# A change to a kernel

A Trainium2 kernel in raw Bass. Each change is traced through the code before it is run; then its result is given, and at the end why.

## The inputs

From the reference program:

~~~python
kernel_name = 'mk_gnn_preln_d2_gnn_r32_5f2463'
~~~

The reference program's inputs, by name, type and shape:

~~~text
x: float32 [3125, 128]
src: int32 [103125]
dst: int32 [103125]
edge_weight: float32 [103125]
L0_gnn_W_S_w: float32 [128, 128]
L0_gnn_W_S_b: float32 [128]
L0_gnn_W_N_w: float32 [128, 128]
L0_gnn_W_N_b: float32 [128]
L1_gnn_Wq: float32 [128, 128]
L1_gnn_bq: float32 [128]
L1_gnn_Wk: float32 [128, 128]
L1_gnn_bk: float32 [128]
L1_gnn_Wv: float32 [128, 128]
L1_gnn_bv: float32 [128]
L1_gnn_Ws: float32 [128, 128]
L1_gnn_bs: float32 [128]
~~~

## The kernel

This version passes the check below. Parts that the changes do not touch are left out, as marked.

~~~python
from contextlib import ExitStack
import numpy as np
import concourse.bass as bass
from concourse import mybir
ALU = mybir.AluOpType
ACT = mybir.ActivationFunctionType
AX = mybir.AxisListType.X
F32 = mybir.dt.float32
BF16 = mybir.dt.bfloat16
I32 = mybir.dt.int32
P = 128
N = 3125
D = 128
E = 103125
NT = -(-N // P)
NP = NT * P
# ... lines 17 to 27 left out
QN = 32
# ... lines 29 to 31 left out
KEYS = 2 * NT
# ... lines 33 to 36 left out
assert EC * P == EP and NQ % 2 == 0 and GP * KEYS <= 512 and 2 * SLOTS == P
BIG = 2.0 ** 100
SMALL = 2.0 ** 60
HC = 5
NC = NT // HC
CW = HC * P
CA = 3 * P
# ... lines 44 to 54 stand in the diff
FH = FD // 2
def build_gnn(nc, x, dst, dst_next, dst_rows, samples, src, edge_weight, ids, consts, slow_iota,
              ws_t, wn_t, wq, wk, wv, wskip, b_s, b_n, bq, bk, bv, b_skip, out):
    outer = ExitStack()
    with outer:
        def sem(name):
            return outer.enter_context(nc.semaphore(name))
        def sb(stack, name, shape, dt=F32):
            return stack.enter_context(nc.sbuf_tensor(name, shape, dt))
        records = nc.dram_tensor("records", (EP + TAIL, REC), BF16).ap()
        gt = nc.dram_tensor("gt", (NT, P, NT, P), F32).ap()
        wt = nc.dram_tensor("wt", (NT, P, NT, P), F32).ap()
        bank = [outer.enter_context(nc.psum_tensor(f"bank{i}", [P, 2, 512], F32)) for i in range(4)]
        def ps(i):
# ... lines 69 to 75 stand in the diff
        bcol = sb(outer, "bcol", [P, 4])
        brow = sb(outer, "brow", [P, 3, D])
        ident = sb(outer, "ident", [P, P])
        ident_b = sb(outer, "ident_b", [P, P], BF16)
        ones = sb(outer, "ones", [P, P])
        mean = sb(outer, "mean", [P, NT])
        rstd = sb(outer, "rstd", [P, NT])
        flag = sb(outer, "flag", [1, 1], I32)
# ... lines 84 to 89 stand in the diff
            sem(n) for n in ("s_samp", "s_dst", "s_src", "s_w", "s_const", "s_x", "s_wts"))
        v_step = sem("v_step")
        s_ewx = sem("s_ewx")
# ... lines 93 to 103 left out
        s_init = sem("s_init")
# ... lines 105 to 108 left out
        s_tp = sem("s_tp")
        s_hT = sem("s_hT")
        s_hn = sem("s_hn")
# ... lines 112 to 118 stand in the diff
        s1 = ExitStack()
        win_stack = ExitStack()
        xt = sb(win_stack, "xt", [P, FIELDS, NB * P], BF16)
# ... lines 122 to 177 left out
        fs_load, fs_exp, fs_cvt, fs_num, fs_oh, fs_used, fs_mm, fs_ev, fs_st, fs_free = (
            sem(n) for n in ("fs_load", "fs_exp", "fs_cvt", "fs_num", "fs_oh", "fs_used", "fs_mm", "fs_ev", "fs_st", "fs_free"))
        s3 = ExitStack()
        wload = sb(s3, "wload", [P, NL, LB, CW])
        wsb = sb(s3, "wsb", [P, 5, CW])
        s3.close()
        wl = [sem(f"wl{k}") for k in range(NL)]
        turned = sem("turned")
        wevac_a = sem("wevac_a")
        wevac_v = sem("wevac_v")
        l0_mm = sem("l0_mm")
        agg_ready = sem("agg_ready")
        agg_out = sem("agg_out")
# ... lines 191 to 215 stand in the diff
            return win4[:, :, 0:SLOTS, cell].rearrange("p (b s) e -> p b s e", s=2)
        @block.sync
        def _(sp):
            sp.dma_start(samp_i[:], samples.to_broadcast([P, NCH])).then_inc(s_samp, 16)
# ... lines 220 to 227 left out
            sp.dma_start(xs[:, 0:NT - 1, :], x[0:full, :].rearrange("(t p) f -> p t f", p=P)).then_inc(s_x, 16)
            sp.dma_start(xs[0:N - full, NT - 1, :], x[full:N, :]).then_inc(s_x, 16)
            for i, w in enumerate((ws_t, wn_t, wq, wk, wv, wskip)):
                sp.dma_start(wts[:, i, :], w).then_inc(s_wts, 16)
            for i, b in enumerate((b_s, bq, bk)):
                sp.dma_start(bcol[:, i:i + 1], b.rearrange("(p a) -> p a", a=1)).then_inc(s_wts, 16)
            for i, b in enumerate((b_n, bv, b_skip)):
                sp.dma_start(brow[:, i, :], b.rearrange("(a f) -> a f", a=1).to_broadcast([P, D])).then_inc(s_wts, 16)
            sp.wait_ge(s_rec, 1)
            sp.dma_start(records[0:EP, :].rearrange("(p c) f -> p c f", p=P), rec[:]).then_inc(s_recst, 16)
# ... lines 238 to 245 stand in the diff
            end_stage(sp, 1)
            with sp.If(slow):
# ... lines 248 to 252 left out
                with sp.Fori(0, NF) as c:
                    with sp.Fori(0, NT) as h:
                        sp.wait_ge(fs_ev, (c * NT + h) * 4 + 8)
                        for table, k in ((gt, 0), (wt, 1)):
# ... lines 257 to 260 left out
                        sp.sem_inc(fs_free, 1)
# ... lines 262 to 274 left out
            end_stage(sp, 2)
            with sp.Fori(0, NC) as c:
                first_tile = sp.snap(c * HC)
                for k in range(NL):
                    sp.wait_ge(turned, c * NT + LB * (k + 1))
                    sp.dma_start(
                        wload[:, k, :, :],
# ... lines 282 to 309 stand in the diff
            pool.memset(ones[:], 1.0).then_inc(s_init, 1)
# ... lines 311 to 316 stand in the diff
                pool.indirect_dma_start(chunk[:, k, :], None, dst_rows,
                                        bass.IndirectOffsetOnAxis(first_i[:, k:k + 1], 0)).then_inc(s_chunk, 16)
            pool.wait_ge(s_start, 1)
            pool.wait_ge(s_recst, 32)
            for k in range(NW):
                pool.indirect_dma_start(win[:, k, :], None, records,
                                        bass.IndirectOffsetOnAxis(start_i[:, k:k + 1], 0)).then_inc(s_win, 16)
# ... lines 324 to 326 left out
            end_stage(pool, 1)
            with pool.If(slow):
                pass
            with pool.Else():
                with pool.Fori(0, NQ // 2) as i:
                    for u in range(2):
                        pool.wait_ge(onehot, (i * 2 + u) * 4 + 2)
                        pool.tensor_tensor(oh_key[:, u, 3, :, :], oh_key[:, u, 0, :, :],
                                           xt[:, F_W + 2:F_W + 3, bass.ds((i * 2 + u) * QN, QN)].to_broadcast([P, KEYS, QN]),
# ... lines 336 to 356 stand in the diff
                for n, (a, k) in enumerate(TG):
                    act.wait_ge(s_tp, first_count + n + 1)
                    nc.scalar.activation(hT[:, a * P:(a + k) * P], ps(n % 2)[:, 0:k * P], ACT.Relu).then_inc(s_hT, 1)
            relu_turned(0)
            for b in range(NB):
                act.wait_ge(s_xt, b + 1)
                nc.scalar.copy(xt[:, :, b * P:(b + 1) * P],
# ... lines 364 to 367 left out
            end_stage(act, 1)
            with act.If(slow):
                act.wait_ge(fs_load, 64)
                nc.scalar.activation(f_w[:], f_w[:], ACT.Exp, scale=-1.0).then_inc(fs_exp, 1)
                with act.Fori(0, NF) as c:
                    with act.Fori(0, NT) as h:
                        act.wait_ge(fs_mm, c * NT + h + 1)
                        act.wait_ge(fs_free, c * NT + h + 1)
                        for a in range(2):
                            nc.scalar.activation(f_g[:, 0, a * FH:(a + 1) * FH], ps(a)[:, 0:FH], ACT.Identity,
                                                 bias=-SMALL, scale=BIG).then_inc(fs_ev, 1)
                            nc.scalar.copy(f_g[:, 1, a * FH:(a + 1) * FH], ps(2 + a)[:, 0:FH]).then_inc(fs_ev, 1)
            with act.Else():
                def evacuate(i, v):
                    if not (isinstance(i, int) and i == 0):
                        act.wait_ge(st[v], i * 32)
                    for u in range(2):
                        for g in range(NG):
                            act.wait_ge(groups, 2 * NG + ((i * 2 + v) * 2 + u) * NG + g + 1)
                            def place(buf):
                                half = buf[:, v, :, u * 2 * QN:(u + 1) * 2 * QN].rearrange("p h (s n) -> p n s h", s=2)
# ... lines 389 to 391 left out
                            nc.scalar.activation(place(gst), pairs(g % 2), ACT.Identity, bias=-SMALL,
                                                 scale=BIG).then_inc(evacs, 1)
# ... lines 394 to 401 left out
            with act.Fori(0, NC) as c:
                for b in range(NT):
                    act.wait_ge(turned, NT + c * NT + b + 1)
                    act.wait_ge(l0_mm, c * NT + b + 1)
                    nc.scalar.copy(wsb[:, b % 5, CA:CW], ps(2 * (b % 2) + 1)[:, 0:CW - CA]).then_inc(wevac_a, 1)
                act.wait_ge(agg_ready, c + 1)
                nc.scalar.activation(kT[:, bass.ds(c * CW, CA)], ps(4)[:, 0:CA], ACT.Relu,
                                     bias=bcol[:, 0:1]).then_inc(agg_out, 1)
                nc.scalar.activation(kT[:, bass.ds(c * CW + CA, CW - CA)], ps(5)[:, 0:CW - CA], ACT.Relu,
                                     bias=bcol[:, 0:1]).then_inc(agg_out, 1)
            act.wait_ge(s_var, 2)
            nc.scalar.activation(rstd[:], rstd[:], ACT.Sqrt, bias=eps_col[:, 0:1], scale=1.0 / D).then_inc(s_std, 1)
            relu_turned(len(TG))
            act.wait_ge(s_qb, 1)
            for n, (a, k) in enumerate(TG):
                act.wait_ge(s_kq, 2 * n + 1)
                nc.scalar.activation(kT[:, a * P:(a + k) * P], ps(2)[:, 0:k * P], ACT.Identity,
                                     bias=bcol[:, 2:3]).then_inc(s_kqev, 1)
                act.wait_ge(s_kq, 2 * n + 2)
# ... lines 421 to 450 stand in the diff
            def step(ins):
                ins.then_inc(v_step, 1)
# ... lines 453 to 458 left out
            for k in range(NW):
                step(V.tensor_scalar(junk[:, k % 2, 0:NCH], samp_f[:], nid[:, k:k + 1], 0.0, ALU.is_lt, ALU.add,
                                     accum_out=cnt[:, k:k + 1]))
# ... lines 462 to 468 stand in the diff
            dve.wait_ge(s_src, 16)
            step(V.tensor_scalar(t_i[:], src_i[:], P - 1, None, ALU.bitwise_and))
            step(V.tensor_copy(rec[:, :, R_LO], t_i[:]))
            step(V.tensor_scalar(t_i[:], src_i[:], 7, None, ALU.arith_shift_right))
            step(V.tensor_scalar(rec[:, :, R_HI], t_i[:], 1.0, None, ALU.add))
            dve.wait_ge(s_ewx, 1)
            step(V.tensor_copy(rec[:, :, R_W], w_in[:]))
            step(V.tensor_tensor(t_f[:], w_in[:], rec[:, :, R_W], ALU.subtract))
            step(V.tensor_copy(rec[:, :, R_W + 1], t_f[:]))
            step(V.tensor_tensor(t_f[:], t_f[:], rec[:, :, R_W + 1], ALU.subtract))
            V.tensor_copy(rec[:, :, R_W + 2], t_f[:]).then_inc(s_rec, 1)
            def layernorm(k):
# ... lines 481 to 484 left out
                V.tensor_reduce(rstd[:], qt3, AX, ALU.add).then_inc(s_var, 1)
                dve.wait_ge(s_std, k)
                step(V.reciprocal(mean[:], rstd[:]))
                V.tensor_tensor(kt3, kt3, mean[:].unsqueeze(2).to_broadcast([P, NT, D]), ALU.mult).then_inc(s_xn, 1)
# ... lines 489 to 495 left out
            for k in range(NW):
                step(V.tensor_scalar(junk[:, k % 2, 0:CHUNK], chunk_f[:, k, :], nid[:, k:k + 1], 0.0, ALU.is_lt, ALU.add,
                                     accum_out=cnt2[:, k:k + 1]))
            step(V.scalar_tensor_tensor(out=start_f[:], in0=first[:], scalar=float(CHUNK), in1=cnt2[:],
                                        op0=ALU.mult, op1=ALU.add))
            V.tensor_copy(start_i[:], start_f[:]).then_inc(s_start, 1)
            V.tensor_copy(lo_tab[:], ctab[:, 0:P].unsqueeze(2).to_broadcast([P, P, QN])).then_inc(s_tab, 1)
            V.tensor_copy(key_tab[:], ctab[:, 2 * P:2 * P + KEYS].unsqueeze(2).to_broadcast([P, KEYS, QN])).then_inc(s_tab, 1)
# ... lines 504 to 510 stand in the diff
                                 ALU.is_equal))
            step(V.tensor_tensor(over[:], win32[:, :, SLOTS, 0], nid[:], ALU.is_equal))
            step(V.tensor_reduce(bad[:, 1:2], over[:], AX, ALU.add))
            V.tensor_reduce(badsum[:], bad[:], AX, ALU.add).then_inc(s_bad, 1)
            V.tensor_tensor(xin_field(F_KEY), win_field(R_HI), valid[:].rearrange("p (b s) e -> p b s e", s=2),
                            ALU.mult).then_inc(s_xin, 1)
# ... lines 517 to 547 left out
            with dve.Else():
                with dve.Fori(0, NQ // 2) as i:
                    for u in range(2):
# ... lines 551 to 557 left out
                        for w in range(2):
                            V.tensor_tensor(oh_key[:, u, 1 + w, :, :], oh_key[:, u, 0, :, :], along(F_W + w, KEYS),
                                            ALU.mult).then_inc(onehot, 1)
            end_stage(dve, 2)
            with dve.Fori(0, NC) as c:
                for b in range(NT):
                    dve.wait_ge(turned, NT + c * NT + b + 1)
                    dve.wait_ge(l0_mm, c * NT + b + 1)
                    V.tensor_copy(wsb[:, b % 5, 0:CA], ps(2 * (b % 2))[:, 0:CA]).then_inc(wevac_v, 1)
            for n, (a, k) in enumerate(TG):
                dve.wait_ge(s_r0, n + 1)
                V.tensor_tensor(xs[:, a:a + k, :], xs[:, a:a + k, :],
                                ps(6 + n % 2)[:, 0:k * D].rearrange("p (t f) -> p t f", f=D), ALU.add).then_inc(s_x1, 1)
            dve.wait_ge(s_x1, len(TG))
            step(V.tensor_scalar(bcol[:, 3:4], bcol[:, 1:2], float(D) ** -0.5, None, ALU.mult))
            layernorm(2)
# ... lines 574 to 659 stand in the diff
            def turn_rows(first_count, src3, done, banks, free):
                for n, (a, k) in enumerate(TG):
                    if n >= 2:
                        pe.wait_ge(free, first_count + n - 1)
                    for j in range(k):
                        ins = T.transpose(ps(banks + n % 2)[:, j * P:(j + 1) * P], src3[:, a + j, :], ident[:])
                    ins.then_inc(done, 1)
# ... lines 667 to 669 left out
            for n, (a, k) in enumerate(TG):
# ... lines 671 to 673 left out
                for j in range(k):
                    ins = T.matmul(ps(2 + n % 2)[:, j * D:(j + 1) * D], hT[:, (a + j) * P:(a + j + 1) * P], wts[:, WN_, :],
# ... lines 676 to 682 stand in the diff
                if b >= 2:
                    pe.wait_ge(s_xtev, b - 1)
                for f in range(FIELDS):
                    ins = T.transpose(ps(4 + b % 2).bitcast(BF16)[:, f * P:(f + 1) * P], xin[:, b, f, :], ident_b[:])
                ins.then_inc(s_xt, 1)
            pe.wait_ge(s_flag, 1)
            slow = pe.value_load(flag[0:1, 0:1], min_val=0, max_val=1)
            end_stage(pe, 1)
            with pe.If(slow):
                def edge_column(first, tiles_before=None):
                    pe.wait_ge(fs_oh, 3)
                    pe.sem_clear(fs_oh)
                    if first:
                        pe.wait_ge(fs_ev, tiles_before * 4 + 4)
                    for k in range(2):
                        for a in range(2):
                            ins = T.matmul(ps(2 * k + a)[:, 0:FH], f_oh[:], f_od[:, k, a * FH:(a + 1) * FH], start=first,
# ... lines 700 to 707 left out
            with pe.Else():
                with pe.Fori(0, NQ // 2) as i:
                    for u in range(2):
# ... lines 711 to 713 left out
                        for g in range(NG):
                            pe.wait_ge(evacs, (q * NG + g) * 2 + 2)
                            for j in range(GP):
# ... lines 717 to 721 left out
                                ins = T.matmul(ps(g % 2)[:, j * KEYS:(j + 1) * KEYS], lo, oh_key[:, u, 0, :, p],
                                               start=True, stop=True)
                            ins.then_inc(groups, 1)
            end_stage(pe, 2)
            with pe.Fori(0, NC) as c:
                def turn(b):
# ... lines 728 to 730 left out
                    for s in (wevac_a, wevac_v):
                        pe.wait_ge(s, c * NT + max(b, 1))
                    for h in range(HC):
                        to = ps(2 * (b % 2))[:, h * P:(h + 1) * P] if h < 3 else ps(2 * (b % 2) + 1)[:, (h - 3) * P:(h - 2) * P]
                        ins = T.transpose(to, wload[:, k, b % LB, h * P:(h + 1) * P], ident[:])
                    ins.then_inc(turned, 1)
# ... lines 737 to 744 stand in the diff
                    if b + 1 < NT:
                        turn(b + 1)
                    if b == 0:
                        pe.wait_ge(agg_out, c * 2 + 2)
                    product(b)
                T.matmul(ps(4)[:, 0:CA], wts[:, WS_, :], hT[:, bass.ds(c * CW, CA)], start=False, stop=True)
                T.matmul(ps(5)[:, 0:CW - CA], wts[:, WS_, :], hT[:, bass.ds(c * CW + CA, CW - CA)], start=False,
                         stop=True).then_inc(agg_ready, 1)
            pe.wait_ge(agg_out, 2 + 2 * NC)
# ... lines 754 to 756 left out
            pe.wait_ge(s_hT, 2 * len(TG))
            for n, (a, k) in enumerate(TG):
                if n >= 1:
                    pe.wait_ge(s_kqev, 2 * n - 1)
                T.matmul(ps(2)[:, 0:k * P], wts[:, WK_, :], hT[:, a * P:(a + k) * P], start=True, stop=True).then_inc(s_kq, 1)
                if n >= 1:
                    pe.wait_ge(s_kqev, 2 * n)
                T.matmul(ps(3)[:, 0:k * P], wts[:, WQ_, :], hT[:, a * P:(a + k) * P], start=True, stop=True).then_inc(s_kq, 1)
                if n >= 2:
                    pe.wait_ge(s_vev, n - 1)
                for j in range(k):
# ... lines 768 to 832 stand in the diff
           L1_gnn_Wk, L1_gnn_bk, L1_gnn_Wv, L1_gnn_bv, L1_gnn_Ws, L1_gnn_bs):
    import concourse.bacc as bacc
# ... lines 835 to 865 left out
    res = run_bass_kernel_spmd(nc, [{f"in_{k}": v for k, v in arrays.items()}], core_ids=[0])
    return res.results[0]["out_0"]
~~~

## The check

Each version is built for the chip and then run in the instruction-level simulator with its race detector on. The run must end, and the outputs must be finite and agree with the reference within bounds. A version can fail by a data race, a semaphore race, a deadlock, NaN or inf, wrong values, a read of memory that it has not written, or a refusal by the build. The simulator fills memory that was never written with NaN and refuses most reads of bytes that still belong to an earlier tile.

## Change 1, to the kernel above

~~~diff
--- before.py
+++ after.py
@@ -44,11 +44,13 @@
 LB = 5
 NL = NT // LB
 assert NC * HC == NT and NL * LB == NT
-SB = 320
-NS = NP // SB
-SG = -(-NT // 2)
-assert NS * SB == NP and 2 * SB == 5 * P and NS % 2 == 0
-MT = [(0, P), (P, P), (2 * P, SB - 2 * P)]
+SG = [(0, 7), (7, 6), (13, 6), (19, 6)]
+NSG = len(SG)
+RING = 4
+LOOP_FROM, LOOPS = 3, (NT - 4) // RING
+LOOP_TO = LOOP_FROM + LOOPS * RING
+STEPS = NT + 3
+assert sum(n for _, n in SG) == NT and NSG % 2 == 0 and LOOP_TO < NT
 TG = [(a, min(4, NT - a)) for a in range(0, NT, 4)]
 FD = 640
 NF = NP // FD
@@ -69,7 +71,7 @@
             return bank[i // 2][:, i % 2, :]
         xs = sb(outer, "xs", [P, NT, D])
         hT = sb(outer, "hT", [P, NP])
-        hv = sb(outer, "hv", [P, NT, D])
+        hv = sb(outer, "hv", [P, NT, D + 1])
         kT = sb(outer, "kT", [P, NP])
         qT = sb(outer, "qT", [P, NP])
         wts = sb(outer, "wts", [P, 6, D])
@@ -84,6 +86,7 @@
         eps_col = sb(outer, "eps_col", [P, 1])
         WS_, WN_, WQ_, WK_, WV_, WX_ = range(6)
         kt3 = kT[:].rearrange("p (t f) -> p t f", t=NT)
+        hT3 = hT[:].rearrange("p (t f) -> p t f", t=NT)
         qt3 = qT[:].rearrange("p (t f) -> p t f", t=NT)
         stage_end = sem("stage_end")
         s_samp, s_dst, s_src, s_w, s_const, s_x, s_wts = (
@@ -112,7 +115,8 @@
         s_hnev = sem("s_hnev")
         s_xt = sem("s_xt")
         s_xtev = sem("s_xtev")
-        stage = [0]
+        s_skip = sem("s_skip")
+        s_skipev = sem("s_skipev")
         def end_stage(eng, k):
             eng.drain().then_inc(stage_end, 1)
             eng.wait_ge(stage_end, 5 * k)
@@ -191,25 +195,29 @@
         s_r0, s_x1, s_kq, s_kqev, s_v, s_vev, s_qb = (
             sem(n) for n in ("s_r0", "s_x1", "s_kq", "s_kqev", "s_v", "s_vev", "s_qb"))
         s4 = ExitStack()
-        gl_sb = sb(s4, "gl_sb", [P, 2, NT, SB])
-        sm = sb(s4, "sm", [P, 2, NT, SB])
-        mx = sb(s4, "mx", [P, SB])
-        mcol = sb(s4, "mcol", [P, 3])
-        diag = sb(s4, "diag", [P, 3, P])
-        mbc = sb(s4, "mbc", [P, 2, SB])
+        gl_sb = sb(s4, "gl_sb", [P, RING, NT * P])
+        sm = sb(s4, "sm", [P, RING, NT * P])
+        mx = sb(s4, "mx", [P, P])
+        mcol = sb(s4, "mcol", [P, 1])
+        diag = sb(s4, "diag", [P, P])
+        mbc = sb(s4, "mbc", [P, 2, P])
+        rden = sb(s4, "rden", [P, 2, 1])
+        pre = sb(s4, "pre", [P, 2, D])
+        neg = sb(s4, "neg", [P, 2, D])
+        res = sb(s4, "res", [P, 2, D])
         s4.close()
-        s5 = ExitStack()
-        fin = sb(s5, "fin", [P, len(TG), 3, 4 * D])
-        s5.close()
-        gl = [sem("gl0"), sem("gl1")]
+        gl = [sem(f"gl{k}") for k in range(RING)]
         s_ready, masked, mx_ready, mt_ready, m_ready, dg_ready, mb_ready, mbc_ready = (
             sem(n) for n in ("s_ready", "masked", "mx_ready", "mt_ready", "m_ready", "dg_ready", "mb_ready", "mbc_ready"))
-        sub_done, exp_done, p_done, num_ready, denp_ready, den_ready, rd_ready, out_done = (
-            sem(n) for n in ("sub_done", "exp_done", "p_done", "num_ready", "denp_ready", "den_ready", "rd_ready", "out_done"))
-        f_mm, f_ev, f_exp, f_fin, f_st = (sem(n) for n in ("f_mm", "f_ev", "f_exp", "f_fin", "f_st"))
-        denp = mx
-        rden = diag[:].rearrange("p a b -> p (a b)")[:, 0:SB]
+        sub_done, exp_done, p_done, num_ready, rd_ready, pre_ready = (
+            sem(n) for n in ("sub_done", "exp_done", "p_done", "num_ready", "rd_ready", "pre_ready"))
+        neg_ready, pos_step, elu_exp, out_ready, out_st = (
+            sem(n) for n in ("neg_ready", "pos_step", "elu_exp", "out_ready", "out_st"))
         block = outer.enter_context(nc.Block())
+        def score_bank(g):
+            return bank[g % 2][:].rearrange("p a b -> p (a b)")
+        def live(t):
+            return not isinstance(t, int) or 0 <= t < NT
         def xin_field(f):
             return xin[:, :, f, :].rearrange("p b (s e) -> p b s e", s=2)
         def win_field(cell):
@@ -238,8 +246,9 @@
             sp.dma_start(records[EP:EP + TAIL, :], rpad[:].bitcast(BF16)).then_inc(s_recst, 16)
             sp.wait_ge(s_recst, 32)
             for s, n in ((groups, 2 * NG), (evacs, 4), (turned, NT), (l0_mm, 5), (masked, 2),
-                         (wevac_a, 1), (wevac_v, 1), (agg_out, 2), (num_ready, 1), (out_done, 1),
-                         (sub_done, SG), (p_done, 2 * SG), (fs_used, 1), (fs_ev, 4), (fs_free, 1)):
+                         (wevac_a, 1), (wevac_v, 1), (agg_out, 2), (num_ready, RING), (mbc_ready, 1),
+                         (sub_done, 2 * NSG), (p_done, RING * NSG), (pre_ready, 2), (out_ready, 2),
+                         (out_st, 32), (fs_used, 1), (fs_ev, 4), (fs_free, 1)):
                 sp.sem_inc(s, n)
             sp.wait_ge(s_flag, 1)
             slow = sp.value_load(flag[0:1, 0:1], min_val=0, max_val=1)
@@ -282,28 +291,26 @@
                         wt[LB * k:LB * (k + 1), :, bass.ds(first_tile, HC), :].rearrange("b p h n -> p b (h n)"),
                     ).then_inc(wl[k], 16)
             end_stage(sp, 3)
-            half = P // 2
-            pieces = (((0, 0, P), (1, 0, P), (2, 0, half)), ((2, half, half), (3, 0, P), (4, 0, P)))
-            def load_g(i, u):
-                tiles = [sp.snap(i * 5 + b) for b, _, _ in pieces[u]]
-                sp.wait_ge(p_done, (i * 2 + u + 1) * SG)
-                at = 0
-                for tile, (_, n0, n) in zip(tiles, pieces[u]):
-                    sp.dma_start(gl_sb[:, u, :, at:at + n],
-                                 gt[bass.ds(tile, 1), :, :, n0:n0 + n].rearrange("b p h n -> (b p) h n")).then_inc(gl[u], 16)
-                    at += n
-            with sp.Fori(0, NS // 2) as i:
-                load_g(i, 0)
-                load_g(i, 1)
-            end_stage(sp, 4)
-            for n, (a, k) in enumerate(TG):
-                sp.wait_ge(f_fin, n + 1)
-                if a + k < NT:
-                    sp.dma_start(out[a * P:(a + k) * P, :].rearrange("(t p) f -> p t f", p=P),
-                                 fin[:, n, 2, :].rearrange("p (t f) -> p t f", f=D)).then_inc(f_st, 16)
+            def load_g(t, v):
+                tile = t if isinstance(t, int) else sp.snap(t)
+                sp.wait_ge(p_done, (t + 1) * NSG)
+                sp.dma_start(gl_sb[:, v, :], gt[bass.ds(tile, 1), :, :, :].rearrange("b p h n -> (b p) (h n)")).then_inc(gl[v], 16)
+            def store_rows(t, u):
+                sp.wait_ge(out_ready, 2 + t + 1)
+                if isinstance(t, int):
+                    rows = min(P, N - t * P)
+                    sp.dma_start(out[t * P:t * P + rows, :], res[0:rows, u, :]).then_inc(out_st, 16)
                 else:
-                    sp.dma_start(out[a * P:N, :], fin[0:N - a * P, n, 2, 0:D]).then_inc(f_st, 16)
-            sp.wait_ge(f_st, 16 * len(TG))
+                    sp.dma_start(out[bass.ds(sp.snap(t * P), P), :], res[:, u, :]).then_inc(out_st, 16)
+            for t in range(RING + 1):
+                load_g(t, t % RING)
+            with sp.Fori(0, (NT - 5) // RING) as i:
+                for k in range(RING):
+                    load_g(i * RING + k + 5, (k + 5) % RING)
+                    store_rows(i * RING + k, k % 2)
+            for t in range((NT - 5) // RING * RING, NT):
+                store_rows(t, t % 2)
+            sp.wait_ge(out_st, 32 + 16 * NT)
         @block.gpsimd
         def _(pool):
             pool.memset(xs[:, NT - 1, :], 0.0).then_inc(s_x0, 1)
@@ -311,6 +318,7 @@
             pool.memset(rpad[:, 0:1], float(PAD_NODE)).then_inc(s_init, 1)
             pool.memset(rpad[:, 1:REC // 2], 0.0).then_inc(s_init, 1)
             pool.memset(rec32[:, :, 3], 0.0).then_inc(s_init, 1)
+            pool.memset(hv[:, :, D:D + 1], 1.0).then_inc(s_init, 1)
             pool.memset(eps_col[:], EPS).then_inc(s_init, 1)
             pool.wait_ge(s_idx, 1)
             for k in range(NW):
@@ -336,21 +344,40 @@
                                            ALU.mult).then_inc(part3, 1)
             end_stage(pool, 2)
             end_stage(pool, 3)
-            def subtract_max(sbk, u):
-                pool.wait_ge(mbc_ready, sbk + 1)
-                for g in range(SG):
-                    n = min(2, NT - 2 * g)
-                    pool.tensor_tensor(sm[:, u, 2 * g:2 * g + n, :], sm[:, u, 2 * g:2 * g + n, :],
-                                       mbc[:, u:u + 1, :].to_broadcast([P, n, SB]), ALU.subtract).then_inc(sub_done, 1)
-            with pool.Fori(0, NS // 2) as i:
-                subtract_max(i * 2, 0)
-                subtract_max(i * 2 + 1, 1)
-            end_stage(pool, 4)
+            def subtract_max(t, v):
+                pool.wait_ge(mbc_ready, 1 + t + 1)
+                for a, n in SG:
+                    part = sm[:, v, a * P:(a + n) * P].rearrange("p (h d) -> p h d", d=P)
+                    pool.tensor_tensor(part, part, mbc[:, v % 2:v % 2 + 1, :].to_broadcast([P, n, P]),
+                                       ALU.subtract).then_inc(sub_done, 1)
+            def elu_rows(t, u):
+                pool.wait_ge(pre_ready, 2 + t + 1)
+                pool.tensor_scalar(neg[:, u, :], pre[:, u, :], 0.0, None, ALU.min).then_inc(neg_ready, 1)
+                pool.wait_ge(out_st, 16 * t + 16)
+                pool.tensor_scalar(res[:, u, :], pre[:, u, :], 0.0, -1.0, ALU.max, ALU.add).then_inc(pos_step, 1)
+                pool.wait_ge(pos_step, 2 * t + 1)
+                pool.tensor_tensor(res[:, u, :], res[:, u, :],
+                                   xs[:, bass.ds(t, 1), :].rearrange("p t f -> p (t f)"), ALU.add).then_inc(pos_step, 1)
+                pool.wait_ge(pos_step, 2 * t + 2)
+                pool.wait_ge(elu_exp, t + 1)
+                pool.tensor_tensor(res[:, u, :], res[:, u, :], neg[:, u, :], ALU.add).then_inc(out_ready, 1)
+            def pool_step(t, v):
+                if live(t - 1):
+                    subtract_max(t - 1, (v - 1) % RING)
+                if live(t - 3):
+                    elu_rows(t - 3, (v - 3) % 2)
+            for t in range(LOOP_FROM):
+                pool_step(t, t % RING)
+            with pool.Fori(0, LOOPS) as i:
+                for k in range(RING):
+                    pool_step(i * RING + LOOP_FROM + k, (LOOP_FROM + k) % RING)
+            for t in range(LOOP_TO, STEPS):
+                pool_step(t, t % RING)
         @block.scalar
         def _(act):
             act.wait_ge(s_w, 16)
             nc.scalar.activation(w_in[:], w_in[:], ACT.Exp, scale=-1.0).then_inc(s_ewx, 1)
-            act.wait_ge(s_init, 5)
+            act.wait_ge(s_init, 6)
             act.wait_ge(s_var, 1)
             nc.scalar.activation(rstd[:], rstd[:], ACT.Sqrt, bias=eps_col[:, 0:1], scale=1.0 / D).then_inc(s_std, 1)
             def relu_turned(first_count):
@@ -421,30 +448,27 @@
                 nc.scalar.activation(qT[:, a * P:(a + k) * P], ps(3)[:, 0:k * P], ACT.Identity,
                                      bias=bcol[:, 3:4], scale=float(D) ** -0.5).then_inc(s_kqev, 1)
             end_stage(act, 3)
-            def spread(sbk, u):
-                act.wait_ge(mb_ready, sbk + 1)
-                if not (isinstance(sbk, int) and sbk == 0):
-                    act.wait_ge(sub_done, sbk * SG)
-                nc.scalar.copy(mbc[:, u, :], ps(7)[:, 0:SB]).then_inc(mbc_ready, 1)
-            def exps(sbk, u):
-                for g in range(SG):
-                    n = min(2, NT - 2 * g)
-                    act.wait_ge(sub_done, SG + sbk * SG + g + 1)
-                    nc.scalar.activation(sm[:, u, 2 * g:2 * g + n, :], sm[:, u, 2 * g:2 * g + n, :],
-                                         ACT.Exp).then_inc(exp_done, 1)
-            spread(0, 0)
-            with act.Fori(0, NS // 2 - 1) as i:
-                exps(i * 2, 0)
-                spread(i * 2 + 1, 1)
-                exps(i * 2 + 1, 1)
-                spread(i * 2 + 2, 0)
-            exps(NS - 2, 0)
-            spread(NS - 1, 1)
-            exps(NS - 1, 1)
-            end_stage(act, 4)
-            for n, (a, k) in enumerate(TG):
-                act.wait_ge(f_ev, 4 * n + 2)
-                nc.scalar.activation(fin[:, n, 1, 0:k * D], fin[:, n, 1, 0:k * D], ACT.Exp).then_inc(f_exp, 1)
+            def act_step(t, v):
+                if live(t - 1):
+                    w, s = (v - 1) % RING, t - 1
+                    act.wait_ge(mb_ready, s + 1)
+                    act.wait_ge(sub_done, s * NSG + NSG)
+                    nc.scalar.copy(mbc[:, w % 2, :], ps(7)[:, 0:P]).then_inc(mbc_ready, 1)
+                    for g, (a, n) in enumerate(SG):
+                        act.wait_ge(sub_done, 2 * NSG + s * NSG + g + 1)
+                        part = sm[:, w, a * P:(a + n) * P]
+                        nc.scalar.activation(part, part, ACT.Exp).then_inc(exp_done, 1)
+                if live(t - 3):
+                    act.wait_ge(neg_ready, t - 3 + 1)
+                    u = (v - 3) % 2
+                    nc.scalar.activation(neg[:, u, :], neg[:, u, :], ACT.Exp).then_inc(elu_exp, 1)
+            for t in range(LOOP_FROM):
+                act_step(t, t % RING)
+            with act.Fori(0, LOOPS) as i:
+                for k in range(RING):
+                    act_step(i * RING + LOOP_FROM + k, (LOOP_FROM + k) % RING)
+            for t in range(LOOP_TO, STEPS):
+                act_step(t, t % RING)
         @block.vector
         def _(dve):
             steps = [0]
@@ -462,7 +486,7 @@
             step(V.tensor_scalar(first[:], cnt[:], -1.0, 0.0, ALU.add, ALU.max))
             V.tensor_copy(first_i[:], first[:]).then_inc(s_idx, 1)
             dve.wait_ge(s_dst, 32)
-            dve.wait_ge(s_init, 5)
+            dve.wait_ge(s_init, 6)
             step(V.tensor_copy(rec32[:, :, 0], dst_i[:]))
             step(V.tensor_tensor(t_f[:], dstn_i[:], dst_i[:], ALU.is_lt))
             step(V.tensor_reduce(bad[:, 0:1], t_f[:], AX, ALU.add))
@@ -504,7 +528,7 @@
             dve.wait_ge(s_wts, 16 * 12)
             for n, (a, k) in enumerate(TG):
                 dve.wait_ge(s_hn, n + 1)
-                V.tensor_tensor(hv[:, a:a + k, :], ps(2 + n % 2)[:, 0:k * D].rearrange("p (t f) -> p t f", f=D),
+                V.tensor_tensor(hv[:, a:a + k, 0:D], ps(2 + n % 2)[:, 0:k * D].rearrange("p (t f) -> p t f", f=D),
                                 brow[:, 0:1, :].to_broadcast([P, k, D]), ALU.add).then_inc(s_hnev, 1)
             dve.wait_ge(s_win, 16 * NW)
             step(V.tensor_tensor(valid[:], win32[:, :, 0:SLOTS, 0], nid[:].unsqueeze(2).to_broadcast([P, NW, SLOTS]),
@@ -574,86 +598,72 @@
             V.tensor_scalar(bcol[:, 3:4], bcol[:, 1:2], float(D) ** -0.5, None, ALU.mult).then_inc(s_qb, 1)
             for n, (a, k) in enumerate(TG):
                 dve.wait_ge(s_v, n + 1)
-                V.tensor_tensor(hv[:, a:a + k, :], ps(4 + n % 2)[:, 0:k * D].rearrange("p (t f) -> p t f", f=D),
+                V.tensor_tensor(hv[:, a:a + k, 0:D], ps(4 + n % 2)[:, 0:k * D].rearrange("p (t f) -> p t f", f=D),
                                 brow[:, 1:2, :].to_broadcast([P, k, D]), ALU.add).then_inc(s_vev, 1)
+                dve.wait_ge(s_skip, n + 1)
+                V.tensor_tensor(hT3[:, a:a + k, :], ps(6 + n % 2)[:, 0:k * D].rearrange("p (t f) -> p t f", f=D),
+                                brow[:, 2:3, :].to_broadcast([P, k, D]), ALU.add).then_inc(s_skipev, 1)
             end_stage(dve, 3)
-            def tiles_of(g):
-                return 2 * g, min(2, NT - 2 * g)
-            def g_view(u, g):
-                a, n = tiles_of(g)
-                return gl_sb[:, u, a:a + n, :]
-            def sm_view(u, g):
-                a, n = tiles_of(g)
-                return sm[:, u, a:a + n, :]
-            def mask(sbk, u, par, g):
-                a, n = tiles_of(g)
-                dve.wait_ge(s_ready, sbk * SG + g + 1)
-                V.tensor_tensor(sm_view(u, g),
-                                bank[(par + g) % 2][:, 0:n, 0:SB],
-                                g_view(u, g), ALU.min).then_inc(masked, 1)
-            def weigh(sbk, u, g):
-                dve.wait_ge(exp_done, sbk * SG + g + 1)
-                V.scalar_tensor_tensor(out=sm_view(u, g), in0=g_view(u, g), scalar=0.0, in1=sm_view(u, g),
+            def mask(t, v, g):
+                a, n = SG[g]
+                dve.wait_ge(s_ready, t * NSG + g + 1)
+                V.tensor_tensor(sm[:, v, a * P:(a + n) * P], score_bank(g)[:, 0:n * P],
+                                gl_sb[:, v, a * P:(a + n) * P], ALU.min).then_inc(masked, 1)
+            def weigh(t, v, g):
+                a, n = SG[g]
+                dve.wait_ge(exp_done, t * NSG + g + 1)
+                part = sm[:, v, a * P:(a + n) * P]
+                V.scalar_tensor_tensor(out=part, in0=gl_sb[:, v, a * P:(a + n) * P], scalar=0.0, in1=part,
                                        op0=ALU.max, op1=ALU.mult).then_inc(p_done, 1)
-            def open_mask(sbk, i, u):
-                dve.wait_ge(gl[u], i * 48 + 48)
-                if not isinstance(sbk, int):
-                    dve.wait_ge(num_ready, sbk)
-            def maxima(sbk, u):
-                dve.wait_ge(masked, 2 + (sbk + 1) * SG)
-                V.tensor_reduce(mx[:], sm[:, u, :, :].rearrange("p h d -> p d h"), AX, ALU.max).then_inc(mx_ready, 1)
-                dve.wait_ge(mt_ready, sbk + 1)
-                V.tensor_reduce(mcol[:, 0:2], ps(6)[:, 0:2 * P].rearrange("p (a b) -> p a b", a=2), AX, ALU.max).then_inc(m_ready, 1)
-                V.tensor_reduce(mcol[0:MT[2][1], 2:3], ps(6)[0:MT[2][1], 2 * P:3 * P], AX, ALU.max).then_inc(m_ready, 1)
-                dve.wait_ge(m_ready, sbk * 2 + 2)
-                for c, (a, w) in enumerate(MT):
-                    V.tensor_scalar(diag[0:w, c, 0:w], ident[0:w, 0:w], mcol[0:w, c:c + 1], None, ALU.mult).then_inc(dg_ready, 1)
-            def finish(sbk, u):
-                dve.wait_ge(p_done, 2 * SG + (sbk + 1) * SG)
-                V.tensor_reduce(denp[:], sm[:, u, :, :].rearrange("p h d -> p d h"), AX, ALU.add).then_inc(denp_ready, 1)
-                dve.wait_ge(den_ready, sbk + 1)
-                V.tensor_scalar(rden, ps(5)[:, 0:SB], 1.0, None, ALU.max).then_inc(rd_ready, 1)
-                dve.wait_ge(rd_ready, sbk * 2 + 1)
-                V.reciprocal(rden, rden).then_inc(rd_ready, 1)
-                dve.wait_ge(rd_ready, sbk * 2 + 2)
-                dve.wait_ge(num_ready, 1 + sbk + 1)
-                V.tensor_tensor(qT[:, bass.ds(sbk * SB, SB)], ps(4)[:, 0:SB], rden, ALU.mult).then_inc(out_done, 1)
-            def both(i, u, last=False):
-                w = 1 - u
-                if not last:
-                    open_mask(i * 2 + u + 1, i + u, w)
-                for g in range(SG):
-                    if not last:
-                        mask(i * 2 + u + 1, w, w, g)
-                    weigh(i * 2 + u, u, g)
-                if not last:
-                    maxima(i * 2 + u + 1, w)
-                    dve.wait_ge(mb_ready, i * 2 + u + 2)
-                finish(i * 2 + u, u)
-            open_mask(0, 0, 0)
-            for g in range(SG):
-                mask(0, 0, 0, g)
-            maxima(0, 0)
-            with dve.Fori(0, NS // 2 - 1) as i:
-                both(i, 0)
-                both(i, 1)
-            both(NS // 2 - 1, 0)
-            both(NS // 2 - 1, 1, last=True)
-            end_stage(dve, 4)
-            for n, (a, k) in enumerate(TG):
-                w, t, o = (fin[:, n, j, 0:k * D] for j in range(3))
-                dve.wait_ge(f_mm, n + 1)
-                V.tensor_tensor(w.rearrange("p (t f) -> p t f", f=D),
-                                ps(n % 2)[:, 0:k * D].rearrange("p (t f) -> p t f", f=D),
-                                brow[:, 2:3, :].to_broadcast([P, k, D]), ALU.add).then_inc(f_ev, 1)
-                dve.wait_ge(f_ev, 4 * n + 1)
-                V.tensor_scalar(t, w, 0.0, None, ALU.min).then_inc(f_ev, 1)
-                V.tensor_scalar(w, w, 0.0, None, ALU.max).then_inc(f_ev, 1)
-                dve.wait_ge(f_ev, 4 * n + 3)
-                V.tensor_tensor(w, w, xs[:, a:a + k, :].rearrange("p t f -> p (t f)"), ALU.add).then_inc(f_ev, 1)
-                dve.wait_ge(f_ev, 4 * n + 4)
-                dve.wait_ge(f_exp, n + 1)
-                V.scalar_tensor_tensor(out=o, in0=t, scalar=-1.0, in1=w, op0=ALU.add, op1=ALU.add).then_inc(f_fin, 1)
+            def dve_step(t, v, turn):
+                now, before, two, three = live(t), live(t - 1), live(t - 2), live(t - 3)
+                v2, u3 = (v - 2) % RING, (v - 3) % 2
+                if now:
+                    dve.wait_ge(gl[v], turn * 16 + 16)
+                    dve.wait_ge(num_ready, t + 1)
+                    mask(t, v, 0)
+                if before:
+                    dve.wait_ge(mt_ready, t)
+                    V.tensor_reduce(mcol[:], ps(6)[:, 0:P], AX, ALU.max).then_inc(m_ready, 1)
+                if two:
+                    weigh(t - 2, v2, 0)
+                if before:
+                    dve.wait_ge(m_ready, t)
+                    V.tensor_scalar(diag[:], ident[:], mcol[:, 0:1], None, ALU.mult).then_inc(dg_ready, 1)
+                if three:
+                    dve.wait_ge(num_ready, RING + t - 2)
+                    V.tensor_scalar(rden[:, u3, :], ps(4 + u3)[:, D:D + 1], 1.0, None, ALU.max).then_inc(rd_ready, 1)
+                if now:
+                    mask(t, v, 1)
+                if three:
+                    dve.wait_ge(rd_ready, 2 * (t - 3) + 1)
+                    V.reciprocal(rden[:, u3, :], rden[:, u3, :]).then_inc(rd_ready, 1)
+                if two:
+                    weigh(t - 2, v2, 1)
+                if now:
+                    mask(t, v, 2)
+                if three:
+                    dve.wait_ge(rd_ready, 2 * (t - 3) + 2)
+                    dve.wait_ge(out_ready, t - 3 + 1)
+                    V.scalar_tensor_tensor(out=pre[:, u3, :], in0=ps(4 + u3)[:, 0:D], scalar=rden[:, u3, :],
+                                           in1=hT[:, bass.ds((t - 3) * P, P)], op0=ALU.mult,
+                                           op1=ALU.add).then_inc(pre_ready, 1)
+                if two:
+                    weigh(t - 2, v2, 2)
+                if now:
+                    mask(t, v, 3)
+                if two:
+                    weigh(t - 2, v2, 3)
+                if now:
+                    dve.wait_ge(masked, 2 + (t + 1) * NSG)
+                    V.tensor_reduce(mx[:], sm[:, v, :].rearrange("p (h d) -> p d h", d=P), AX, ALU.max).then_inc(mx_ready, 1)
+            for t in range(LOOP_FROM):
+                dve_step(t, t % RING, 0)
+            with dve.Fori(0, LOOPS) as i:
+                for k in range(RING):
+                    dve_step(i * RING + LOOP_FROM + k, (LOOP_FROM + k) % RING, i + (LOOP_FROM + k) // RING)
+            for t in range(LOOP_TO, STEPS):
+                dve_step(t, t % RING, t // RING)
         @block.tensor
         def _(pe):
             T = nc.tensor
@@ -676,7 +686,7 @@
                                    start=True, stop=True)
                 ins.then_inc(s_hn, 1)
             pe.wait_ge(s_bad, 1)
-            pe.wait_ge(s_init, 5)
+            pe.wait_ge(s_init, 6)
             T.matmul(ps(6)[0:1, 0:1], badsum[:], ones[:, 0:1], start=True, stop=True).then_inc(s_badsum, 1)
             pe.wait_ge(s_xin, FIELDS)
             for b in range(NB):
@@ -737,8 +747,8 @@
                 def product(b):
                     for s in (wevac_a, wevac_v):
                         pe.wait_ge(s, 1 + c * NT + b + 1)
-                    T.matmul(ps(4)[:, 0:CA], hv[:, b, :], wsb[:, b % 5, 0:CA], start=b == 0, stop=False)
-                    T.matmul(ps(5)[:, 0:CW - CA], hv[:, b, :], wsb[:, b % 5, CA:CW], start=b == 0,
+                    T.matmul(ps(4)[:, 0:CA], hv[:, b, 0:D], wsb[:, b % 5, 0:CA], start=b == 0, stop=False)
+                    T.matmul(ps(5)[:, 0:CW - CA], hv[:, b, 0:D], wsb[:, b % 5, CA:CW], start=b == 0,
                              stop=False).then_inc(l0_mm, 1)
                 turn(0)
                 for b in range(NT):
@@ -768,65 +778,65 @@
                     ins = T.matmul(ps(4 + n % 2)[:, j * D:(j + 1) * D], hT[:, (a + j) * P:(a + j + 1) * P], wts[:, WV_, :],
                                    start=True, stop=True)
                 ins.then_inc(s_v, 1)
+                if n >= 2:
+                    pe.wait_ge(s_skipev, n - 1)
+                for j in range(k):
+                    ins = T.matmul(ps(6 + n % 2)[:, j * D:(j + 1) * D], hT[:, (a + j) * P:(a + j + 1) * P], wts[:, WX_, :],
+                                   start=True, stop=True)
+                ins.then_inc(s_skip, 1)
             end_stage(pe, 3)
-            def scores(sbk, u, g):
-                n = min(2, NT - 2 * g)
-                pe.wait_ge(masked, sbk * SG + g + 1)
+            def scores(t, g):
+                a, n = SG[g]
+                pe.wait_ge(masked, t * NSG + g + 1)
                 for j in range(n):
-                    h = 2 * g + j
-                    ins = T.matmul(bank[(u + g) % 2][:, j, 0:SB], kT[:, h * P:(h + 1) * P], qT[:, bass.ds(sbk * SB, SB)],
-                                   start=True, stop=True)
+                    ins = T.matmul(score_bank(g)[:, j * P:(j + 1) * P], kT[:, (a + j) * P:(a + j + 1) * P],
+                                   qT[:, bass.ds(t * P, P)], start=True, stop=True)
                 ins.then_inc(s_ready, 1)
-            def values(sbk, u, g):
-                pe.wait_ge(p_done, 2 * SG + sbk * SG + g + 1)
+            def values(t, v, g):
+                a, n = SG[g]
+                pe.wait_ge(p_done, RING * NSG + t * NSG + g + 1)
                 if g == 0:
-                    pe.wait_ge(out_done, sbk + 1)
-                for h in range(2 * g, min(2 * g + 2, NT)):
-                    ins = T.matmul(ps(4)[:, 0:SB], hv[:, h, :], sm[:, u, h, :], start=h == 0, stop=h == NT - 1)
-                if g == SG - 1:
+                    pe.wait_ge(pre_ready, t + 1)
+                for h in range(a, a + n):
+                    ins = T.matmul(ps(4 + v % 2)[:, 0:D + 1], sm[:, v, h * P:(h + 1) * P], hv[:, h, :], start=h == 0,
+                                   stop=h == NT - 1)
+                if g == NSG - 1:
                     ins.then_inc(num_ready, 1)
-            def maxima_turn(sbk):
-                pe.wait_ge(mx_ready, sbk + 1)
-                for c, (a, w) in enumerate(MT):
-                    ins = T.transpose(ps(6)[0:w, c * P:(c + 1) * P], mx[:, a:a + w], ident[:])
-                ins.then_inc(mt_ready, 1)
-                pe.wait_ge(dg_ready, sbk * 3 + 3)
-                for c, (a, w) in enumerate(MT):
-                    ins = T.matmul(ps(7)[:, a:a + w], ones[0:w, :], diag[0:w, c, 0:w], start=True, stop=True)
-                ins.then_inc(mb_ready, 1)
-            def sums(sbk):
-                pe.wait_ge(denp_ready, sbk + 1)
-                T.matmul(ps(5)[:, 0:SB], ones[:], denp[:], start=True, stop=True).then_inc(den_ready, 1)
-            def both_pe(i, u, last=False):
-                w = 1 - u
-                if not last:
-                    scores(i * 2 + u + 1, w, 0)
-                    scores(i * 2 + u + 1, w, 1)
-                for g in range(SG):
-                    values(i * 2 + u, u, g)
-                    if not last and g + 2 < SG:
-                        scores(i * 2 + u + 1, w, g + 2)
-                if not last:
-                    maxima_turn(i * 2 + u + 1)
-                sums(i * 2 + u)
-            for g in range(SG):
-                scores(0, 0, g)
-            maxima_turn(0)
-            with pe.Fori(0, NS // 2 - 1) as i:
-                both_pe(i, 0)
-                both_pe(i, 1)
-            both_pe(NS // 2 - 1, 0)
-            both_pe(NS // 2 - 1, 1, last=True)
-            end_stage(pe, 4)
-            for n, (a, k) in enumerate(TG):
-                if n >= 2:
-                    pe.wait_ge(f_ev, 4 * (n - 2) + 1)
-                for j in range(k):
-                    t = a + j
-                    T.matmul(ps(n % 2)[:, j * D:(j + 1) * D], qT[:, t * P:(t + 1) * P], ident[:], start=True, stop=False)
-                    ins = T.matmul(ps(n % 2)[:, j * D:(j + 1) * D], hT[:, t * P:(t + 1) * P], wts[:, WX_, :],
-                                   start=False, stop=True)
-                ins.then_inc(f_mm, 1)
+            def pe_step(t, v):
+                now, before, two = live(t), live(t - 1), live(t - 2)
+                following = live(t + 1)
+                if before:
+                    pe.wait_ge(mx_ready, t)
+                    T.transpose(ps(6)[:, 0:P], mx[:], ident[:]).then_inc(mt_ready, 1)
+                if now:
+                    scores(t, 2)
+                if two:
+                    values(t - 2, (v - 2) % RING, 0)
+                if before:
+                    pe.wait_ge(dg_ready, t)
+                    pe.wait_ge(mbc_ready, t)
+                    T.matmul(ps(7)[:, 0:P], ones[:], diag[:], start=True, stop=True).then_inc(mb_ready, 1)
+                if now:
+                    scores(t, 3)
+                if two:
+                    values(t - 2, (v - 2) % RING, 1)
+                if following:
+                    scores(t + 1, 0)
+                if two:
+                    values(t - 2, (v - 2) % RING, 2)
+                if following:
+                    scores(t + 1, 1)
+                if two:
+                    values(t - 2, (v - 2) % RING, 3)
+            scores(0, 0)
+            scores(0, 1)
+            for t in range(LOOP_FROM):
+                pe_step(t, t % RING)
+            with pe.Fori(0, LOOPS) as i:
+                for k in range(RING):
+                    pe_step(i * RING + LOOP_FROM + k, (LOOP_FROM + k) % RING)
+            for t in range(LOOP_TO, STEPS):
+                pe_step(t, t % RING)
 def _layout(a, pad, value):
     return np.concatenate([a, np.full((pad,) + a.shape[1:], value, a.dtype)])
 def kernel(x, src, dst, edge_weight, L0_gnn_W_S_w, L0_gnn_W_S_b, L0_gnn_W_N_w, L0_gnn_W_N_b, L1_gnn_Wq, L1_gnn_bq,
~~~

### Trace

1. Hunks in order.
   - Constants: `SG` gives (start, count) groups 7,6,6,6; `RING = 4`, `LOOPS = 5`, `LOOP_TO = 23`, `STEPS = 28`.
   - `hv` gains column `D`; `hT3` is a view of `hT`; `s_skip`, `s_skipev` are new.
   - The s4 buffers become four-slot `gl_sb`/`sm`, two-slot `mbc`, `rden`, `pre`, `neg`, `res`. `fin` and stage 5 go.
   - sync: new preloads, `load_g`, and `store_rows` with one `out_st`.
   - gpsimd: ones column of `hv`, `subtract_max`, `elu_rows`.
   - scalar: `act_step`. vector: skip rows into `hT3`, `dve_step`.
   - tensor: `s_init` 6, `hv[:, b, 0:D]`, skip matmuls into ps(6)/ps(7), `pe_step`.

2. Space and operands. `gl_sb` and `sm` shrink from 2·25·320·4 = 64000 to 4·3200·4 = 51200 bytes each; `hv` grows by 100. A seven-tile score group takes 896 fp32 of the 1024 in a bank pair, and each 128-wide matmul stays inside one 512 bank. Value outputs are 129 wide, also within one. In the changed lines GpSimd touches only `sm`, `mbc`, `pre`, `neg`, `res`, `xs`, `hv`, all SBUF. The vector `pre` instruction has one PSUM tensor, ps(4+u3), plus SBUF `hT`. Legal on the printed lines.

3. `s_init`: ones, two `rpad`, `rec32`, the `hv` column and `eps_col` make six, and the three printed waits are 6. Uses in omitted lines cannot be seen. Later writes of `hv` stop at `0:D`, so the ones survive; they are first read after stage 3.

4. Does the skip write destroy `hT` too early? For group n the tensor queue issues K, Q, V, then skip; the Trainium skill's TensorE page says matmuls complete in program order. The vector write waits `s_skip >= n+1` and covers only that group's columns. Reuse of ps(6+n%2) waits `s_skipev >= n-1`. The first use follows the second normalisation's turned rows, which follow the `s_x1` reads of those banks. Closed.

5. Score ring. `masked` starts at 2. `scores(t,g)` waits `4t+g+1`, so score number s needs mask s-2; the bank alternates by g and `NSG` is even. t=0: waits 1 and 2 pass, and wait 3 needs mask(0,0). t=10,g=2: wait 43 needs 41 masks, 0 through 40, and number 40 is (10,0), the last user of that pair. Closed.

6. `sm` and `gl_sb` slots. `mask(t)` waits `num_ready >= t+1` from 4: at t=4, value 5 means tile 0's values are done. `load_g(4)` waits `p_done >= 20` from 16, tile 0's four weighs. Load t=7 goes to slot 3 and the vector wait uses turn 1, value 32; loop t=i·4+3+k gives turn i+(3+k)//4, correct through 22, and the tail uses t//4. Each `gl[v]` has one load in flight, since the next needs the weighs after the wait. Closed.

7. Maxima chain. `mx` for t is rewritten after `mt_ready >= t`, the transpose of t-1. `diag` for t-1 follows the same transpose, which PE runs after its earlier broadcast matmul. ps(7) waits `mbc_ready >= t`, from 1: the copy for t-2. `mbc` slot s%2 waits `sub_done >= 4s+4` from 8: subtractions of s-2. These waits meet the slots' reuse.

8. Values. Output ps(4+t%2) waits `pre_ready >= t+1` from 2, so tile t-2 is consumed. `rden` and reciprocal have `rd_ready` 2s+1 and 2s+2. Orientation: `sm` is [source, destination], so the matmul gives destination rows, column 128 the denominator; `hT3` holds skip rows in the same layout. The last add yields max(x,0)-1+xs+exp(min(x,0)), as before.

9. Could the engines lock? At step t, PE's transpose needs step t-1's maxima, vector's `mt_ready` needs that transpose, and scores(t,0),(t,1) were issued at PE step t-1. Scores(t,2) needs mask(t,0), the first vector act. Weigh(t-2) needs exponentials from scalar step t-1. `pre(s)` needs output s-2, finished at gpsimd step s+1. SP issues load t+5 before store t, needing only weigh t+1, done in vector step t+3. At t=24 `following` is false; steps 25 to 27 drain. No cycle is found.

10. Output ring. `pre(s)` waits `out_ready >= s+1` from 2, so rows s-2 have been read. `neg` is reused after gpsimd's own add of s-2, whose exponential came through `elu_exp`. `res[:, u, :]` is overwritten after `pool.wait_ge(out_st, 16 * t + 16)`, meant to say store t-2 has finished.

11. Is that count met only by store t-2? All stores use `.then_inc(out_st, 16)`. At t=2 the wait is 48: 32 preload plus 16 of store 0. Store 1 waits only `out_ready >= 4`, set by `elu_rows(1)`, which waited `out_st >= 32`, satisfied by the preload. Gpsimd issues `elu_rows(1)` before the t=2 wait, so store 1 may be in flight beside store 0. SP's only wait between them is load 6's `p_done`, which says nothing of store 0.

12. Middle trip, t=10: the wait is 192 = 32 + 10·16, counted by stores 0 to 9, although store 9 is meant to be number... this count needs correcting.

13. Corrected: 16·10+16 = 176 = 32 + 9·16, stores 0 to 8. Store 9 waited `out_ready`, whose row waited only for store 7. So increments of 8 and 9 can both contribute. The Trainium skill's DMA page says completion is not FIFO per issuing engine and that two in-flight DMAs sharing a semaphore can meet such a wait early, asking for one semaphore per in-flight slot. Store 9's partial counts can thus let `res` slot 0 be rewritten while store 8 reads it. No other line closes this: `neg_ready`, `pos_step` and `elu_exp` never touch a store. The final wait, 32+16·25 = 432, is a total and sound.

14. By contrast the printed DMA waits elsewhere are totals (`s_wts` 192, `s_recst` 32) or have per-slot semaphores (`gl`, `wl`, `st`). `out_st` is the one printed ring wait at a partial total with two transfers possibly outstanding.

15. Weighing. Space, shapes, numerics and progress close. The one fault is the `out_st` wait, first reachable at row tile 2; the ambiguous count precedes the resulting overwrite of `res`, so a semaphore race would be reported before a data race. In ordinary timing a small store probably ends well before the next, so values may be right, and a detector treating one queue's stores as ordered would let it through. The forecast is a semaphore race, with moderate confidence.

Verdict before the run: it fails with a semaphore race (chance of passing: 36 in 100).

### Result

The version failed with a semaphore race.

~~~text
SemaphoreRace: Pool (I-693) waits for semaphore $191 out_st >= 48, which can be met by SP (I-290) (incremented it to 48) and also by SP (I-312) (incremented it to 64): on hardware the wait may pass after either.
~~~

## Trying a fix

Steps 11 and 13 found this fault. Pool's `out_st >= 48` is the wait of row tile 2: preload 32 plus store 0, SP's I-290. Store 1, SP's I-312, brings 64 and is ordered after neither. The repair is one semaphore per `res` slot.

~~~diff
--- before.py
+++ after.py
@@ -212,6 +212,7 @@
         sub_done, exp_done, p_done, num_ready, rd_ready, pre_ready = (
             sem(n) for n in ("sub_done", "exp_done", "p_done", "num_ready", "rd_ready", "pre_ready"))
-        neg_ready, pos_step, elu_exp, out_ready, out_st = (
-            sem(n) for n in ("neg_ready", "pos_step", "elu_exp", "out_ready", "out_st"))
+        neg_ready, pos_step, elu_exp, out_ready = (
+            sem(n) for n in ("neg_ready", "pos_step", "elu_exp", "out_ready"))
+        out_st = [sem("out_st0"), sem("out_st1")]
         block = outer.enter_context(nc.Block())
         def score_bank(g):
@@ -249,5 +250,5 @@
                          (wevac_a, 1), (wevac_v, 1), (agg_out, 2), (num_ready, RING), (mbc_ready, 1),
                          (sub_done, 2 * NSG), (p_done, RING * NSG), (pre_ready, 2), (out_ready, 2),
-                         (out_st, 32), (fs_used, 1), (fs_ev, 4), (fs_free, 1)):
+                         (out_st[0], 16), (out_st[1], 16), (fs_used, 1), (fs_ev, 4), (fs_free, 1)):
                 sp.sem_inc(s, n)
             sp.wait_ge(s_flag, 1)
@@ -300,7 +301,7 @@
                 if isinstance(t, int):
                     rows = min(P, N - t * P)
-                    sp.dma_start(out[t * P:t * P + rows, :], res[0:rows, u, :]).then_inc(out_st, 16)
+                    sp.dma_start(out[t * P:t * P + rows, :], res[0:rows, u, :]).then_inc(out_st[u], 16)
                 else:
-                    sp.dma_start(out[bass.ds(sp.snap(t * P), P), :], res[:, u, :]).then_inc(out_st, 16)
+                    sp.dma_start(out[bass.ds(sp.snap(t * P), P), :], res[:, u, :]).then_inc(out_st[u], 16)
             for t in range(RING + 1):
                 load_g(t, t % RING)
@@ -311,5 +312,6 @@
             for t in range((NT - 5) // RING * RING, NT):
                 store_rows(t, t % 2)
-            sp.wait_ge(out_st, 32 + 16 * NT)
+            for u in range(2):
+                sp.wait_ge(out_st[u], 16 + 16 * ((NT + 1 - u) // 2))
         @block.gpsimd
         def _(pool):
@@ -354,5 +356,5 @@
                 pool.wait_ge(pre_ready, 2 + t + 1)
                 pool.tensor_scalar(neg[:, u, :], pre[:, u, :], 0.0, None, ALU.min).then_inc(neg_ready, 1)
-                pool.wait_ge(out_st, 16 * t + 16)
+                pool.wait_ge(out_st[u], 8 * (t - u) + 16)
                 pool.tensor_scalar(res[:, u, :], pre[:, u, :], 0.0, -1.0, ALU.max, ALU.add).then_inc(pos_step, 1)
                 pool.wait_ge(pos_step, 2 * t + 1)
~~~

Each slot's next store follows the wait for its previous one, through `out_ready`, so no uncounted increment can race. Row tiles 0 and 1 wait for the preload 16, tiles 2 and 3 for 32, tile 10 for 96; the final totals are 224 and 208. The parity `u` stays constant because `RING` is even. The patch adds one semaphore. The main risk is a second fault in the new rings, which the first message hid; their recounted waits close. Chance of passing: 84 in 100.

The patched version passed the check.

The run confirms that one count per `res` slot removes the race, and that no second fault of the new rings was hidden behind it in the simulator; the patched version was not run on a chip. The patch cures the fault: the next store of a slot is issued only after the rows behind that slot's wait. It gives up nothing: stores of the two slots may still overlap. The printed lines show no other place to mend.

## Why change 1 failed

The deciding rule is on the Trainium skill's DMA page: a DMA's engines add their counts separately, and completion is not in issue order, so increments of two stores in flight can together fill a wait meant for one. Before the change, `fin` had a slot for each group and `f_st` was waited for only as a total, so no slot was refilled behind a partial count. On a chip, by that page, the wait can pass while the older store still reads `res`, which gpsimd then overwrites (not run).

The trace in hindsight. Steps 11 and 13 decided it and hold. Step 12 is false in "the wait is 192 = 32 + 10·16": 16·10+16 is 176 = 32 + 9·16, stores 0 to 8, as step 13 itself put right. Step 15's remark that a small store "probably ends well before the next" was a guess; the result settles its doubt about the detector: it does not treat the increments of these two stores as ordered because one queue issues them. The first failure left step 9's freedom from deadlock and step 3's omitted lines open; the patched version, which keeps those lines, ran to the end and passed.

To carry over. When a ring of buffers is filled or drained by DMAs, check whether a partial-count wait on their semaphore can be filled by a later DMA that may already be in flight; one semaphore per slot, with the next DMA of that slot issued only after the wait, closes it.
